# A change to a kernel

A Trainium2 kernel in raw Bass. Each change is traced through the code before it is run; then its result is given, and at the end why.

## The inputs

The reference program's inputs, by name, type and shape:

~~~text
x: float32 [32, 32, 512]
cond_128: float32 [32, 128]
fside_S_0: float32 [32]
L0_cond_weight: float32 [32, 8, 9]
L0_cond_c_weight: float32 [32, 128]
L0_ffn_gate_w: float32 [512, 8]
L0_ffn_up_w: float32 [512, 1024]
L0_ffn_down_w: float32 [1024, 512]
L0_ffn_fc1_w: float32 [512, 256]
L0_ffn_fc2_w: float32 [256, 512]
L0_ffn_expert_w: float32 [256, 256]
L0_ffn_ln_gamma: float32 [512]
L0_ffn_ln_beta: float32 [512]
L1_cond_W0: float32 [128, 128]
L1_cond_b0: float32 [128]
L1_cond_W1: float32 [128, 128]
L1_cond_b1: float32 [128]
L1_cond_W2: float32 [128, 8]
L1_cond_b2: float32 [8]
L1_cond_weight: float32 [8, 32, 32, 1]
L1_cond_bias_k: float32 [8, 32]
L1_ffn_W: float32 [512, 512]
L1_ffn_b: float32 [512]
L1_ffn_Wq: float32 [256, 512]
L1_ffn_Wk: float32 [256, 512]
L1_ffn_A: float32 [8, 16, 512]
L1_ffn_Bm: float32 [8, 512, 16]
~~~

## The kernel

This version passes the check below. Parts that the changes do not touch are left out, as marked.

~~~python
import math
from contextlib import ExitStack
import concourse.bass as bass
from concourse import mybir
F32 = mybir.dt.float32
F32R = mybir.dt.float32r
ALU = mybir.AluOpType
ACT = mybir.ActivationFunctionType
AX_X = mybir.AxisListType.X
P = 128
BANK = 512
def bass_adaln_ffn(
# ... lines 13 to 41 left out
):
    N, C, L = x.shape
    CD = cond_128.shape[1]
    INT = L0_ffn_up_w.shape[1]
    LAT = L0_ffn_fc1_w.shape[1]
    NE = L0_ffn_gate_w.shape[1]
    KT = L0_cond_weight.shape[2]
    CG = L0_cond_weight.shape[1]
    KE, CHID = L1_cond_W2.shape[1], L1_cond_W0.shape[1]
# ... lines 51 to 53 left out
    SPT = P // C
    TILES = N // SPT
    HALVES = 2
    TPH = TILES // HALVES
    NPH = N // HALVES
    TOKH = TPH * P
    PH = L // P
    IC = INT // P
    LC = LAT // P
    G = C // CG
    QW = E * DK
    HH = E * R // 2
    EH = E // 2
    QKW = QW + HH
    NWIN = 3
    PADK = KT // 2
# ... lines 70 to 72 left out
    NR = 3
    xt_dram = x.rearrange("(t s) c l -> (s c) t l", s=SPT)
    out_dram = out.rearrange("(t s) c l -> (s c) t l", s=SPT)
    with ExitStack() as ctx:
        def sb(name, shape, dt=F32, scope=ctx):
            return scope.enter_context(nc.sbuf_tensor(name, shape, dt))
        def sem(name):
            return ctx.enter_context(nc.semaphore(name))
        PS = ctx.enter_context(nc.psum_tensor("PS", [P, 8, BANK], F32))
        D = [PS[:, b, :] for b in range(4)]
        U = [PS[:, 4, :], PS[:, 5, :]]
        M = [PS[:, 6, :], PS[:, 7, :]]
        QK = [(U[0], U[1]), (M[0], M[1])]
        ident = sb("ident", [P, P])
        ones = sb("ones", [P, P])
        X = sb("X", [P, TILES, L])
        XS = sb("XS", [P, NPH, XW])
        wconv = sb("wconv", [P, NWIN, P])
# ... lines 91 to 94 left out
        fc_hi = sb("fc_hi", [P, PH, LAT], F32R)
# ... lines 96 to 98 left out
        gate = sb("gate", [P, PH, NE])
        gamma = sb("gamma", [P, L])
        rowb = sb("rowb", [P, L])
        B0 = sb("B0", [P, N * C])
        B1 = sb("B1", [P, N * C])
        BD = sb("BD", [P, TILES, P])
        H_hi = sb("H_hi", [P, PH, TOKH], F32R)
        H_lo = sb("H_lo", [P, PH, TOKH], F32R)
# ... lines 107 to 118 left out
        hw = sb("hw", [P, P])
        hwT_hi = sb("hwT_hi", [P, 2, P], F32R)
        hwT_lo = sb("hwT_lo", [P, 2, P], F32R)
        sm = sb("sm", [P, 2, 4, E])
        with ExitStack() as early:
            def se(name, shape):
                return sb(name, shape, F32, early)
            c_nat = se("c_nat", [N, CD])
# ... lines 127 to 138 stand in the diff
            W1 = se("W1", [CHID, CHID])
            W2 = se("W2", [CHID, KE])
            b0 = se("b0", [CHID, 1])
            b1 = se("b1", [CHID, 1])
            b2 = se("b2", [N, KE])
            h1 = se("h1", [CHID, N])
            h2 = se("h2", [CHID, N])
            att = se("att", [N, 4, KE])
            attT = se("attT", [KE, N])
            wk = se("wk", [KE, C, C])
            bk = se("bk", [KE, C])
# ... lines 150 to 155 left out
        with ExitStack() as raw:
            up_raw = sb("up_raw", [P, PH, INT], F32, raw)
            dn_raw = sb("dn_raw", [P, IC, L], F32, raw)
            fc_raw = sb("fc_raw", [P, PH, LAT], F32, raw)
            fc2 = sb("fc2", [P, LC, L], F32, raw)
        wT_hi = sb("wT_hi", [P, PH, L], F32R)
        wT_lo = sb("wT_lo", [P, PH, L], F32R)
        qkT_hi = sb("qkT_hi", [P, PH, 2, QKW], F32R)
        qkT_lo = sb("qkT_lo", [P, PH, 2, QKW], F32R)
        bT_hi = sb("bT_hi", [P, L], F32R)
        bT_lo = sb("bT_lo", [P, L], F32R)
        w_raw = XS[:].rearrange("p n w -> p (n w)")[:, 0:PH * L].rearrange("p (c l) -> p c l", c=PH)
        tflat = tf[:].rearrange("p a b c -> p (a b c)")
        a_raw = tflat[:, 0:L]
# ... lines 170 to 176 stand in the diff
        ld_fc = sem("ld_fc")
        ld_gate = sem("ld_gate")
        ld_dn = [sem(f"ld_dn{i}") for i in range(2)]
        ld_cond = sem("ld_cond")
        ld_gb = sem("ld_gb")
        ld_b = sem("ld_b")
        ld_w = sem("ld_w")
        ld_qk = sem("ld_qk")
# ... lines 185 to 197 stand in the diff
        s_exTp = sem("s_exTp")
        s_exT = sem("s_exT")
        s_E2p = sem("s_E2p")
# ... lines 201 to 213 left out
        s_BD = sem("s_BD")
# ... lines 215 to 218 left out
        s_fch = sem("s_fch")
# ... lines 220 to 224 left out
        s_wg = sem("s_wg")
        xs_v = sem("xs_v")
        xs_a = sem("xs_a")
# ... lines 228 to 253 left out
        s_x1 = sem("s_x1")
        s_xb = sem("s_xb")
        s_yp = sem("s_yp")
        s_yb = sem("s_yb")
        s_Yh = sem("s_Yh")
        s_Y = sem("s_Y")
        s_x1b = sem("s_x1b")
        s_qkp = sem("s_qkp")
# ... lines 262 to 268 left out
        s_hw = sem("s_hw")
        s_hwp = sem("s_hwp")
        s_hwh = sem("s_hwh")
        s_hwT = sem("s_hwT")
        s_res = sem("s_res")
# ... lines 274 to 280 stand in the diff
                return [((wT_hi if hi else wT_lo)[:, p, :], M[g % 2])]
            if what == "b":
                return [((bT_hi if hi else bT_lo)[:], M[g % 2])]
            t = qkT_hi if hi else qkT_lo
            if what == "qk":
# ... lines 286 to 291 stand in the diff
            h, c = divmod(i, IC)
            if c == IC - 1:
# ... lines 294 to 299 stand in the diff
            dst = XS[C * j:C * (j + 1), a * SPT:b * SPT, 1:1 + P]\
                .rearrange("p (t s) m -> p t s m", s=SPT)[:, :, s]
            if eng is nc.vector:
                return nc.vector.tensor_copy(dst, src)
# ... lines 304 to 323 stand in the diff
                sp.dma_start(qk_raw[:, i], w.rearrange("(c p) l -> p c l", p=P)).then_inc(ld_qk, 16)
            sp.wait_ge(s_conv, TILES)
            sp.dma_start(w_raw, L1_ffn_W.rearrange("(c p) l -> p c l", p=P)).then_inc(ld_w, 16)
            sp.wait_ge(s_gp, TILES)
            sp.wait_ge(s_H, TILES)
            sp.dma_start(a_raw, L1_ffn_A.rearrange("e r l -> (e r) l")).then_inc(ld_ab, 16)
            bv = L1_ffn_Bm.rearrange("e (c p) r -> p c e r", p=P)
            for c in range(PH):
                sp.dma_start(b_raw[:, c], bv[:, c]).then_inc(ld_ab, 16)
            sp.wait_ge(s_xb, TILES)
            sp.dma_start(rowb[:], L1_ffn_b.partition_broadcast(P)).then_inc(ld_b, 16)
            for T in range(TILES):
                sp.wait_ge(s_fin, T + 1)
                sp.dma_start(out_dram[:, T, :], X[:, T, :]).then_inc(s_out, 16)
            sp.wait_ge(s_out, 16 * TILES)
        @block.gpsimd
        def _(pool):
            nc.gpsimd.memset(ident[:], 0.0).then_inc(s_ident, 1)
            nc.gpsimd.memset(wc_pad[:], 0.0).then_inc(s_zero, 1)
# ... lines 343 to 356 stand in the diff
            nc.gpsimd.memset(BD[:], 0.0).then_inc(s_zero, 1)
            pool.wait_ge(s_fch, 1)
            nc.gpsimd.tensor_tensor(fc_lo[:], fc_raw[:], fc_hi[:].bitcast(F32), ALU.subtract).then_inc(s_fc, 1)
            for c in range(IC):
                pool.wait_ge(s_dnh, c + 1)
                nc.gpsimd.tensor_tensor(dn_lo[:, c, :], dn_raw[:, c, :], dn_hi[:, c, :].bitcast(F32),
# ... lines 363 to 370 stand in the diff
            def norm_scale(T):
                t = T % TPH
                pool.wait_ge(s_mv, T + 1)
                if T >= TPH:
                    pool.wait_ge(s_x1, T - TPH + 1)
                nc.gpsimd.tensor_scalar(ve[:, t:t + 1], mv[:, t, 1:2], EPS, 1.0, ALU.add, ALU.mult)\
# ... lines 377 to 379 left out
            def add_bias(h):
                for t in range(TPH):
                    T = h * TPH + t
                    pool.wait_ge(s_yp, T + 1)
                    nc.gpsimd.tensor_tensor(X[:, T, :], X[:, T, :], rowb[:], ALU.add).then_inc(s_x1b, 1)
            add_beta(0)
            add_beta(1)
            for T in range(TILES):
                norm_scale(T)
            pool.wait_ge(ld_b, 16)
            add_bias(0)
# ... lines 391 to 413 stand in the diff
            def split_dn(c):
                act.wait_ge(ld_dn[c // (IC // 2)], 16)
                nc.scalar.activation(dn_hi[:, c, :], dn_raw[:, c, :], ACT.Copy).then_inc(s_dnh, 1)
            def split_H(T):
                t = T % TPH
                act.wait_ge(s_tf, T + 1)
                nc.scalar.activation(H_hi[:, :, t * P:(t + 1) * P], tf[:, T % 2], ACT.Copy).then_inc(s_Hh, 1)
# ... lines 421 to 425 left out
            def up_split(i):
# ... lines 427 to 429 left out
                nc.scalar.activation(R_hi[:, i % NR], U[i % 2], ACT.Copy).then_inc(s_Rh, 1)
            def scale_rows(h):
                act.wait_ge(s_sbp, h + 1)
                nc.scalar.activation(sbc[:], M[0], ACT.Copy).then_inc(s_sb, 1)
            def lat_split(n):
                act.wait_ge(s_lats, n + 1)
                nc.scalar.activation(lat_hi[:, n % LC], M[(n + 1) % LC], ACT.Copy).then_inc(s_lath, 1)
            def group_split(g):
                act.wait_ge(s_wgp, g + 1)
# ... lines 439 to 451 stand in the diff
            split_up(0)
            split_H(0)
# ... lines 454 to 459 stand in the diff
            act.wait_ge(s_att, 3)
            nc.scalar.activation(att[:, 2, :], att[:, 1, :], ACT.Exp, accum_out=att[:, 3, 0:1]).then_inc(s_aexp, 1)
            split_H(2)
            split_up(2)
            for i in range(LC):
                act.wait_ge(s_E2p, i + 1)
                nc.scalar.activation(ex_hi[:, i, :], (D[3], M[1])[i], ACT.Copy).then_inc(s_E2h, 1)
# ... lines 467 to 472 left out
            for b in range(2):
                ag = D[b].rearrange("p (o t s) -> p s t o", t=TILES, s=SPT)
                for s in range(SPT):
                    last = nc.scalar.activation(BD[C * s:C * (s + 1), :, C * s + b * (C // 2):C * s + (b + 1) * (C // 2)],
                                                ag[0:C, s], ACT.Copy)
            last.then_inc(s_BD, 1)
            for i in range(2):
                act.wait_ge(s_B1p, i + 1)
                nc.scalar.activation(B1[:, i * BANK:(i + 1) * BANK], D[2 + i], ACT.Copy).then_inc(s_B1, 1)
            for h in range(HALVES):
# ... lines 483 to 500 stand in the diff
                for n in range(LC):
                    lat_split(h * LC + n)
# ... lines 503 to 505 left out
                for c in range(2, IC):
                    up_relu(i0 + c)
                    up_split(i0 + c)
                    if h == 0:
# ... lines 510 to 529 stand in the diff
                    act.wait_ge(s_pr, T)
                nc.scalar.activation(qs[:], QK[T % 2][0][:, 0:QW], ACT.Copy).then_inc(s_q, 1)
            def exp_scores(T):
                act.wait_ge(s_nmx, T + 1)
                nc.scalar.activation(sm[:, T % 2, 2, :], sm[:, T % 2, 0, :], ACT.Exp, scale=SCALE,
                                     bias=sm[:, T % 2, 1, 1:2], accum_out=sm[:, T % 2, 3, 0:1]).then_inc(s_e, 1)
            def hw_split(T):
                act.wait_ge(s_hwp, T + 1)
# ... lines 538 to 558 stand in the diff
                                        ALU.subtract).then_inc(s_up, 1)
            def add_ctx(T):
                dve.wait_ge(s_conv, T + 1)
                dve.wait_ge(s_B0, 2)
# ... lines 563 to 565 left out
                nc.vector.tensor_tensor(
                    tf[:, T % 2].rearrange("m p (n o) -> m n p o", o=C),
# ... lines 568 to 570 left out
            def split_H(T):
                t = T % TPH
                dve.wait_ge(s_Hh, T + 1)
                hs = slice(t * P, (t + 1) * P)
# ... lines 575 to 604 left out
            def group_split(g):
                dve.wait_ge(s_wgh, g + 1)
                for (lo, src), (hi, _) in zip(wg_dst(g, False), wg_dst(g, True)):
                    last = nc.vector.tensor_tensor(lo, src, hi.bitcast(F32), ALU.subtract)
                last.then_inc(s_wg, 1)
            def norm_stats(T):
                dve.wait_ge(s_ffn, T + 1)
                nc.vector.bn_stats(st6[:, T % 2], D[T % TPH]).then_inc(s_bn, 1)
                dve.wait_ge(s_bn, T + 1)
                if T >= TPH:
                    dve.wait_ge(s_ve, T - TPH + 1)
                nc.vector.bn_aggr(mv[:, T % TPH], st6[:, T % 2]).then_inc(s_mv, 1)
                dve.wait_ge(s_mv, T + 1)
                if T == 0:
                    dve.wait_ge(ld_gb, 32)
                nc.vector.scalar_tensor_tensor(D[T % TPH], D[T % TPH], mv[:, T % TPH, 0:1], gamma[:],
                                               ALU.subtract, ALU.mult).then_inc(s_cen, 1)
            def norm_apply(T):
                dve.wait_ge(s_rstd, T + 1)
                dve.wait_ge(s_cen, T + 1)
                dve.wait_ge(s_xb, T + 1)
                nc.vector.scalar_tensor_tensor(X[:, T, :], D[T % TPH], rstd[:, T % TPH:T % TPH + 1], X[:, T, :],
                                               ALU.mult, ALU.add).then_inc(s_x1, 1)
            nc.vector.memset(ones[:], 1.0).then_inc(s_ones, 1)
            dve.wait_ge(s_cTp, 1)
            nc.vector.tensor_copy(cT[:], M[0][:, 0:N]).then_inc(s_cT, 1)
# ... lines 631 to 658 stand in the diff
            add_ctx(1)
            split_up(1)
            split_H(1)
            dve.wait_ge(s_lgp, 1)
            nc.vector.tensor_tensor(att[:, 0, :], D[0][0:N, 0:KE], b2[:], ALU.add).then_inc(s_att, 1)
            dve.wait_ge(s_att, 1)
            nc.vector.reduce_max(att[:, 3, 1:2], att[:, 0, :], AX_X).then_inc(s_att, 1)
            dve.wait_ge(s_att, 2)
            nc.vector.tensor_scalar(att[:, 1, :], att[:, 0, :], att[:, 3, 1:2], None, ALU.subtract).then_inc(s_att, 1)
# ... lines 668 to 688 left out
            for h in range(HALVES):
# ... lines 690 to 720 left out
                for c in range(2, IC):
                    up_square(i0 + c)
# ... lines 723 to 745 stand in the diff
                nc.vector.tensor_tensor(pr[:], QK[T % 2][1][:, 0:QW], qs[:], ALU.mult).then_inc(s_pr, 1)
                dve.wait_ge(s_pr, T + 1)
                nc.vector.reduce_sum(s[:, 0, :], pr[:].rearrange("p (e d) -> p e d", e=E), AX_X).then_inc(s_sc, 1)
                dve.wait_ge(s_sc, T + 1)
                nc.vector.reduce_max(s[:, 1, 0:1], s[:, 0, :], AX_X).then_inc(s_mx, 1)
                dve.wait_ge(s_mx, T + 1)
                nc.vector.tensor_scalar(s[:, 1, 1:2], s[:, 1, 0:1], -SCALE, None, ALU.mult).then_inc(s_nmx, 1)
            def weigh(T):
                s = sm[:, T % 2]
                dve.wait_ge(s_e, T + 1)
                nc.vector.reciprocal(s[:, 3, 1:2], s[:, 3, 0:1]).then_inc(s_rc, 1)
                dve.wait_ge(s_rc, T + 1)
                if T:
                    dve.wait_ge(s_hwp, T)
                for a in range(2):
                    last = nc.vector.scalar_tensor_tensor(
                        hw[:, a * HH:(a + 1) * HH].rearrange("p (e r) -> p e r", e=EH),
                        QK[T % 2][a][:, QW:QKW].rearrange("p (e r) -> p e r", e=EH), s[:, 3, 1:2],
                        s[:, 2, a * EH:(a + 1) * EH].unsqueeze(2).broadcast_to([P, EH, R]), ALU.mult, ALU.mult)
                last.then_inc(s_hw, 1)
            def hw_split(T):
                dve.wait_ge(s_hwh, T + 1)
                nc.vector.tensor_tensor(hwT_lo[:, T % 2], QK[T % 2][0][:, 0:P], hwT_hi[:, T % 2].bitcast(F32),
                                        ALU.subtract).then_inc(s_hwT, 1)
            def finish(T):
# ... lines 771 to 794 stand in the diff
            def mm3(o, lh, ll, rh, rl, start, stop):
                nc.tensor.matmul(o, lh, rh, start=start, stop=False)
                nc.tensor.matmul(o, lh, rl, start=False, stop=False)
                return nc.tensor.matmul(o, ll, rh, start=False, stop=stop)
            def conv(T):
                if T >= 2:
                    pe.wait_ge(s_tf, T - 1)
                if T >= TPH:
                    pe.wait_ge(s_R, IC)
                for s in range(SPT):
                    for a in range(NWIN):
                        last = nc.tensor.matmul(U[T % 2][:, s * P:(s + 1) * P],
                                                XS[:, T % TPH * SPT + s, a:a + P], wconv[:, a],
                                                start=(a == 0), stop=(a == NWIN - 1))
                last.then_inc(s_conv, 1)
            def gate_logits(T):
                pe.wait_ge(s_tf, T + 1)
                if T == 0:
                    pe.wait_ge(ld_gate, 16)
                if T >= 2:
# ... lines 815 to 820 stand in the diff
                    last = nc.tensor.matmul(M[T % 2][:, 0:NE], tf[:, T % 2, p], gate[:, p],
                                            start=(p == 0), stop=(p == PH - 1))
                last.then_inc(s_gp, 1)
            def up(i):
                h, c = divmod(i, IC)
# ... lines 826 to 831 left out
                for p in range(PH):
                    last = mm3(U[i % 2], up_hi[:, c, p], up_lo[:, c, p], H_hi[:, p], H_lo[:, p],
                               p == 0, p == PH - 1)
                last.then_inc(s_upp, 1)
            def scale_rows(h):
                pe.wait_ge(s_diag, TPH * (h + 1))
                for t in range(TPH):
                    last = nc.tensor.matmul(M[0][:, t * P:(t + 1) * P], ones[:], sbc[:, t * P:(t + 1) * P],
                                            start=True, stop=True)
                last.then_inc(s_sbp, 1)
            def latent(n):
# ... lines 843 to 849 left out
                for p in range(PH):
                    last = mm3(M[(n + 1) % LC], fc_hi[:, p, c * P:(c + 1) * P], fc_lo[:, p, c * P:(c + 1) * P],
                               H_hi[:, p], H_lo[:, p], p == 0, p == PH - 1)
                last.then_inc(s_latp, 1)
            def down(i):
# ... lines 855 to 858 left out
                for t in range(TPH):
# ... lines 860 to 865 left out
                    ts = slice(t * P, (t + 1) * P)
                    last = mm3(D[t], R_hi[:, i % NR, ts], R_lo[:, i % NR, ts], dn_hi[:, c], dn_lo[:, c],
# ... lines 868 to 870 left out
                    elif t == TPH - 1:
                        last.then_inc(s_down, 1)
            def routed(h):
                pe.wait_ge(s_lat, LC * (h + 1))
                for t in range(TPH):
                    ts = slice(t * P, (t + 1) * P)
                    for c in range(LC):
                        mm3(D[t], lat_hi[:, c, ts], lat_lo[:, c, ts], ex_hi[:, c], ex_lo[:, c], False, False)
            def turn_group(g):
# ... lines 880 to 886 stand in the diff
                if what == "qk" and p == 0:
                    pe.wait_ge(ld_qk, 32)
                ps = slice(p * P, (p + 1) * P)
                src = {
                    "w": lambda k: w_raw[:, k, ps],
                    "qk": lambda k: qk_raw[:, k // LC, k % LC, ps],
                    "a": lambda k: a_raw[:, k * P:(k + 1) * P],
                    "b": lambda k: b_raw[:, k].rearrange("p e r -> p (e r)"),
                }[what]
# ... lines 896 to 916 stand in the diff
            conv(0)
# ... lines 918 to 923 stand in the diff
            for mc in range(LC):
                for lc in range(LC):
                    last = nc.tensor.transpose(D[2][:, mc * LAT + lc * P:mc * LAT + (lc + 1) * P],
                                               exraw[:, lc, mc * P:(mc + 1) * P], ident[:])
# ... lines 928 to 935 stand in the diff
            pe.wait_ge(ld_fc2, 16)
            for lc in range(LC):
                if lc:
                    pe.wait_ge(s_top, 2)
                for mc in range(LC):
                    last = nc.tensor.matmul((D[3], M[1])[lc], exT[:, mc, lc * P:(lc + 1) * P], fc2[:, mc],
                                            start=(mc == 0), stop=(mc == LC - 1))
                last.then_inc(s_E2p, 1)
# ... lines 944 to 949 left out
            for o in range(C):
                last = nc.tensor.matmul(D[o // (C // 2)][0:C, o % (C // 2) * N:(o % (C // 2) + 1) * N],
                                        wk[:, o], attT[:], start=True, stop=True)
            last.then_inc(s_AGp, 1)
# ... lines 954 to 956 left out
            for i in range(2):
                if i:
                    pe.wait_ge(s_E2, 1)
                nc.tensor.matmul(D[2 + i], ones[0:KE, :], pf1[:, i * BANK:(i + 1) * BANK], start=True, stop=True)\
# ... lines 961 to 968 stand in the diff
                            gate_logits(TPH + t - 1)
                    gate_logits(TILES - 1)
                up(h * IC)
                up(h * IC + 1)
                scale_rows(h)
                for n in range(LC):
                    latent(h * LC + n)
                for c in range(IC):
                    if c + 2 < IC:
                        up(h * IC + c + 2)
# ... lines 979 to 1040 stand in the diff
        'L1_cond_bias_k', 'L1_ffn_W', 'L1_ffn_b', 'L1_ffn_Wq', 'L1_ffn_Wk', 'L1_ffn_A', 'L1_ffn_Bm']
_OUTS = [((32, 32, 512), 'float32')]
def kernel(**inputs):
# ... lines 1044 to 1060 left out
~~~

## The check

Each version is built for the chip and then run in the instruction-level simulator with its race detector on. The run must end, and the outputs must be finite and agree with the reference within bounds. A version can fail by a data race, a semaphore race, a deadlock, NaN or inf, wrong values, a read of memory that it has not written, or a refusal by the build. The simulator fills memory that was never written with NaN and refuses most reads of bytes that still belong to an earlier tile.

## Change 1, to the kernel above

~~~diff
--- before.py
+++ after.py
@@ -127,12 +127,10 @@
             cw_nat = se("cw_nat", [C, CD])
             cT = se("cT", [CD, N])
             prod0 = se("prod0", [CD, N, C])
-            fside = se("fside", [1, C])
+            fsb = se("fsb", [P, C])
             wc_nat = se("wc_nat", [C, CG, KT])
-            WKW = 15
-            wc_pad = se("wc_pad", [P, CG, WKW])
-            blk = se("blk", [P, SPT, G])
-            gmask = se("gmask", [P, G])
+            wc_pad = se("wc_pad", [C, NWIN * PH + PH - 1, C])
+            gmask = se("gmask", [C, G])
             exraw = se("exraw", [P, LC, LAT])
             exT = se("exT", [P, LC, LAT])
             W0 = se("W0", [CD, CHID])
@@ -170,7 +168,7 @@
         b_raw = tflat[:, L:2 * L].rearrange("p (c e r) -> p c e r", c=PH, e=E)
         ld_c = sem("ld_c")
         ld_wc = sem("ld_wc")
-        ld_x = [sem(f"ld_x{i}") for i in range(TILES // 2)]
+        ld_x = [sem(f"ld_x{i}") for i in range(4)]
         ld_ex = sem("ld_ex")
         ld_fc2 = sem("ld_fc2")
         ld_up = [sem(f"ld_up{i}") for i in range(2)]
@@ -185,13 +183,13 @@
         ld_ab = sem("ld_ab")
         s_ones = sem("s_ones")
         s_ident = sem("s_ident")
-        s_blk = sem("s_blk")
         s_zero = sem("s_zero")
         s_gmask = sem("s_gmask")
         s_cTp = sem("s_cTp")
         s_cT = sem("s_cT")
         s_prod0 = sem("s_prod0")
         s_wcp = sem("s_wcp")
+        s_wcT = sem("s_wcT")
         s_wconv = sem("s_wconv")
         s_B0p = sem("s_B0p")
         s_B0 = sem("s_B0")
@@ -274,7 +272,8 @@
         s_fin = sem("s_fin")
         s_out = sem("s_out")
         block = ctx.enter_context(nc.Block())
-        wgroups = [("w", p) for p in range(PH)] + [("a", 0), ("b", 0)] + [("qk", p) for p in range(PH)]
+        wgroups = [("qk", p) for p in range(PH)] + [("w", p) for p in range(PH)] + [("a", 0), ("b", 0)]
+        GPC = 2
         def wg_dst(g, hi):
             what, p = wgroups[g]
             if what == "w":
@@ -286,6 +285,8 @@
                 return [(t[:, p, :, 0:QW], M[g % 2].rearrange("p (a q) -> p a q", a=2))]
             return [(t[:, :, a, QW:QKW],
                      M[g % 2].rearrange("p (c a q) -> p a c q", c=PH, a=2)[:, a]) for a in range(2)]
+        def mix_bank(T):
+            return (M[T] if T < 2 else D[T % TPH]).rearrange("p (c t) -> p c t", c=PH)
         def bcast_mid(ap, n):
             return ap.unsqueeze(1).broadcast_to([ap.shape[0], n, *ap.shape[1:]])
         def down_done(eng, i):
@@ -294,6 +295,13 @@
                 eng.wait_ge(s_ffn, TPH * (h + 1))
             else:
                 eng.wait_ge(s_down, h * (IC - 1) + c + 1)
+        XPARTS = [(0, 1), (1, 2), (2, TPH), (TPH, TILES)]
+        def phase_copies(eng, t0, t1):
+            for s in range(SPT):
+                for j in range(PH):
+                    if (PH * s + j < 10) == (eng is nc.vector):
+                        last = phase_copy(eng, s, j, t0, t1)
+            return last
         def phase_copy(eng, s, j, t0, t1):
             src = X[C * s:C * (s + 1), t0:t1, :].rearrange("p t (m j) -> p t m j", j=PH)[:, :, :, j]
             a, b = t0 % TPH, (t1 - 1) % TPH + 1
@@ -304,20 +312,25 @@
             return nc.scalar.activation(dst, src, ACT.Copy)
         @block.sync
         def _(sp):
-            for i in range(TPH // 2):
-                sp.dma_start(X[:, 2 * i:2 * i + 2, :], xt_dram[:, 2 * i:2 * i + 2, :]).then_inc(ld_x[i], 16)
-            sp.dma_start(exraw[:], L0_ffn_expert_w.rearrange("(c p) m -> p c m", p=P)).then_inc(ld_ex, 16)
+            def load_x(i):
+                t0, t1 = XPARTS[i]
+                sp.dma_start(X[:, t0:t1, :], xt_dram[:, t0:t1, :]).then_inc(ld_x[i], 16)
+            sp.dma_start(c_nat[:], cond_128).then_inc(ld_c, 16)
+            load_x(0)
+            load_x(1)
+            load_x(2)
+            for dst, src in ((W0, L1_cond_W0), (W1, L1_cond_W1), (W2, L1_cond_W2)):
+                sp.dma_start(dst[:], src).then_inc(ld_cond, 16)
             upv = L0_ffn_up_w.rearrange("(m p) i -> m p i", p=PH)
             sp.dma_start(up_raw[:, :, 0:INT // 2], upv[:, :, 0:INT // 2]).then_inc(ld_up[0], 16)
             sp.dma_start(fc2[:], L0_ffn_fc2_w.rearrange("(c p) l -> p c l", p=P)).then_inc(ld_fc2, 16)
+            sp.dma_start(fc_raw[:], L0_ffn_fc1_w.rearrange("(m p) i -> m p i", p=PH)).then_inc(ld_fc, 16)
             sp.dma_start(up_raw[:, :, INT // 2:INT], upv[:, :, INT // 2:INT]).then_inc(ld_up[1], 16)
-            sp.dma_start(fc_raw[:], L0_ffn_fc1_w.rearrange("(m p) i -> m p i", p=PH)).then_inc(ld_fc, 16)
             dnv = L0_ffn_down_w.rearrange("(c p) l -> p c l", p=P)
             for i in range(2):
                 cs = slice(i * IC // 2, (i + 1) * IC // 2)
                 sp.dma_start(dn_raw[:, cs, :], dnv[:, cs, :]).then_inc(ld_dn[i], 16)
-            for i in range(TPH // 2, TILES // 2):
-                sp.dma_start(X[:, 2 * i:2 * i + 2, :], xt_dram[:, 2 * i:2 * i + 2, :]).then_inc(ld_x[i], 16)
+            load_x(3)
             sp.dma_start(gamma[:], L0_ffn_ln_gamma.partition_broadcast(P)).then_inc(ld_gb, 16)
             sp.dma_start(rowb[:], L0_ffn_ln_beta.partition_broadcast(P)).then_inc(ld_gb, 16)
             for i, w in enumerate((L1_ffn_Wq, L1_ffn_Wk)):
@@ -343,14 +356,13 @@
             pool.wait_ge(s_ident, 1)
             nc.gpsimd.affine_select(out=ident[:], in_=ident[:], compare_op=ALU.not_equal, fill=1.0, base=0,
                                     pattern=[[-1, P]], channel_multiplier=1).then_inc(s_ident, 1)
-            nc.gpsimd.memset(blk[:], 1.0).then_inc(s_blk, 1)
-            pool.wait_ge(s_blk, 1)
-            pat = [[-C, SPT], [-CG, G]]
-            nc.gpsimd.affine_select(out=blk[:], in_=blk[:], compare_op=ALU.is_ge, fill=0.0, base=0,
-                                    pattern=pat, channel_multiplier=1).then_inc(s_blk, 1)
-            pool.wait_ge(s_blk, 2)
-            nc.gpsimd.affine_select(out=blk[:], in_=blk[:], compare_op=ALU.is_ge, fill=0.0, base=CG - 1,
-                                    pattern=[[C, SPT], [CG, G]], channel_multiplier=-1).then_inc(s_blk, 1)
+            nc.gpsimd.memset(gmask[:], 1.0).then_inc(s_gmask, 1)
+            pool.wait_ge(s_gmask, 1)
+            nc.gpsimd.affine_select(out=gmask[:], in_=gmask[:], compare_op=ALU.is_ge, fill=0.0, base=0,
+                                    pattern=[[-CG, G]], channel_multiplier=1).then_inc(s_gmask, 1)
+            pool.wait_ge(s_gmask, 2)
+            nc.gpsimd.affine_select(out=gmask[:], in_=gmask[:], compare_op=ALU.is_ge, fill=0.0, base=CG - 1,
+                                    pattern=[[CG, G]], channel_multiplier=-1).then_inc(s_gmask, 1)
             nc.gpsimd.memset(XS[:, :, 0:1], 0.0)
             nc.gpsimd.memset(XS[:, :, XW - 1:XW], 0.0).then_inc(s_zero, 1)
             nc.gpsimd.memset(nhalf[:], -0.5)
@@ -363,8 +375,8 @@
                                         ALU.subtract).then_inc(s_dn, 1)
             pool.wait_ge(ld_gb, 32)
             def add_beta(h):
-                pool.wait_ge(xs_v, (2, 3)[h])
-                pool.wait_ge(xs_a, (2, 3)[h])
+                pool.wait_ge(xs_v, (3, 4)[h])
+                pool.wait_ge(xs_a, (3, 4)[h])
                 for t in range(TPH):
                     T = h * TPH + t
                     nc.gpsimd.tensor_tensor(X[:, T, :], X[:, T, :], rowb[:], ALU.add).then_inc(s_xb, 1)
@@ -391,23 +403,19 @@
             add_bias(1)
         @block.scalar
         def _(act):
-            act.dma_start(c_nat[:], cond_128).then_inc(ld_c, 16)
             act.dma_start(cw_nat[:], L0_cond_c_weight).then_inc(ld_c, 16)
-            act.dma_start(fside[:], fside_S_0.rearrange("(a o) -> a o", a=1)).then_inc(ld_c, 16)
-            wcv = L0_cond_weight.rearrange("(g o) i k -> g i o k", g=G)
-            for g in range(G):
-                act.dma_start(wc_nat[CG * g:CG * (g + 1)], wcv[g]).then_inc(ld_wc, 16)
-            for dst, src in ((W0, L1_cond_W0), (W1, L1_cond_W1), (W2, L1_cond_W2), (bk, L1_cond_bias_k)):
-                act.dma_start(dst[:], src).then_inc(ld_cond, 16)
+            act.dma_start(wc_nat[:], L0_cond_weight).then_inc(ld_wc, 16)
+            act.dma_start(fsb[:], fside_S_0.partition_broadcast(P)).then_inc(ld_c, 16)
+            act.dma_start(gate[:], L0_ffn_gate_w.rearrange("(m p) e -> m p e", p=PH)).then_inc(ld_gate, 16)
+            act.dma_start(bk[:], L1_cond_bias_k).then_inc(ld_cond, 16)
             for dst, src in ((b0, L1_cond_b0), (b1, L1_cond_b1)):
                 act.dma_start(dst[:], src.rearrange("(p a) -> p a", a=1)).then_inc(ld_cond, 16)
             act.dma_start(b2[:], L1_cond_b2.partition_broadcast(N)).then_inc(ld_cond, 16)
             act.dma_start(wk[:], L1_cond_weight.rearrange("k o i a -> k o (i a)")).then_inc(ld_cond, 16)
-            act.dma_start(gate[:], L0_ffn_gate_w.rearrange("(m p) e -> m p e", p=PH)).then_inc(ld_gate, 16)
-            def shift_copies(t0, t1):
-                for j in range(PH):
-                    last = phase_copy(nc.scalar, SPT - 1, j, t0, t1)
-                last.then_inc(xs_a, 1)
+            act.dma_start(exraw[:], L0_ffn_expert_w.rearrange("(c p) m -> p c m", p=P)).then_inc(ld_ex, 16)
+            def shift_copies(i):
+                act.wait_ge(ld_x[i], 16)
+                phase_copies(nc.scalar, *XPARTS[i]).then_inc(xs_a, 1)
             def split_up(c):
                 act.wait_ge(ld_up[c // (IC // 2)], 16)
                 nc.scalar.activation(up_hi[:, c], up_raw[:, :, c * P:(c + 1) * P], ACT.Copy).then_inc(s_uph, 1)
@@ -439,13 +447,8 @@
                 for dst, src in wg_dst(g, True):
                     last = nc.scalar.activation(dst, src, ACT.Copy)
                 last.then_inc(s_wgh, 1)
-            act.wait_ge(ld_x[0], 16)
-            shift_copies(0, 2)
-            for i in range(2):
-                act.wait_ge(s_B0p, i + 1)
-                nc.scalar.activation(B0[:, i * BANK:(i + 1) * BANK], D[i], ACT.Copy).then_inc(s_B0, 1)
-            act.wait_ge(ld_x[1], 16)
-            shift_copies(2, 4)
+            for i in range(3):
+                shift_copies(i)
             act.wait_ge(ld_cond, 16 * 8)
             act.wait_ge(s_c1p, 1)
             nc.scalar.activation(h1[:], D[0][:, 0:N], ACT.Gelu, bias=b0[:, 0:1]).then_inc(s_c1, 1)
@@ -454,6 +457,8 @@
             act.wait_ge(s_c2p, 1)
             nc.scalar.activation(h2[:], D[1][:, 0:N], ACT.Gelu, bias=b1[:, 0:1]).then_inc(s_c2, 1)
             split_up(1)
+            act.wait_ge(ld_fc, 16)
+            nc.scalar.activation(fc_hi[:], fc_raw[:], ACT.Copy).then_inc(s_fch, 1)
             split_H(1)
             act.wait_ge(s_exTp, 1)
             nc.scalar.activation(exT[:].rearrange("p c m -> p (c m)"), D[2], ACT.Copy).then_inc(s_exT, 1)
@@ -483,18 +488,14 @@
                 if h:
                     for t in range(TPH):
                         split_H(h * TPH + t)
-                    for t in range(TPH):
-                        pass
                 i0 = h * IC
                 up_relu(i0)
                 up_split(i0)
                 if h == 0:
-                    act.wait_ge(ld_fc, 16)
-                    nc.scalar.activation(fc_hi[:], fc_raw[:], ACT.Copy).then_inc(s_fch, 1)
                     split_up(4)
                 up_relu(i0 + 1)
+                scale_rows(h)
                 up_split(i0 + 1)
-                scale_rows(h)
                 if h == 0:
                     split_dn(0)
                     split_up(5)
@@ -510,20 +511,16 @@
                         if c + 1 < IC:
                             split_dn(c + 1)
                         if c == 3:
-                            act.wait_ge(ld_x[2], 16)
-                            act.wait_ge(ld_x[3], 16)
                             act.wait_ge(s_conv, TPH)
-                            shift_copies(TPH, TILES)
+                            shift_copies(3)
                     else:
-                        group_split(c - 2)
-                if h:
-                    for g in range(IC - 2, len(wgroups)):
-                        group_split(g)
+                        for g in range(GPC * (c - 2), min(GPC * (c - 1), len(wgroups))):
+                            group_split(g)
             def y_split(T):
                 t = T % TPH
                 act.wait_ge(s_yb, T + 1)
                 nc.scalar.activation(H_hi[:, :, t * P:(t + 1) * P],
-                                     M[T % 2].rearrange("p (c t) -> p c t", c=PH), ACT.Copy).then_inc(s_Yh, 1)
+                                     mix_bank(T), ACT.Copy).then_inc(s_Yh, 1)
             def q_copy(T):
                 act.wait_ge(s_qkp, T + 1)
                 if T:
@@ -538,21 +535,19 @@
                 if T >= 2:
                     act.wait_ge(s_res, T - 1)
                 nc.scalar.activation(hwT_hi[:, T % 2], QK[T % 2][0][:, 0:P], ACT.Copy).then_inc(s_hwh, 1)
-            for h in range(HALVES):
-                for t in range(TPH):
-                    y_split(h * TPH + t)
-                for t in range(TPH):
-                    T = h * TPH + t
-                    q_copy(T)
-                    exp_scores(T)
-                    hw_split(T)
+            y_split(0)
+            y_split(1)
+            for T in range(TILES):
+                q_copy(T)
+                if T + 2 < TILES:
+                    y_split(T + 2)
+                exp_scores(T)
+                hw_split(T)
         @block.vector
         def _(dve):
-            def shift_copies(t0, t1):
-                for s in range(SPT - 1):
-                    for j in range(PH):
-                        last = phase_copy(nc.vector, s, j, t0, t1)
-                last.then_inc(xs_v, 1)
+            def shift_copies(i):
+                dve.wait_ge(ld_x[i], 16)
+                phase_copies(nc.vector, *XPARTS[i]).then_inc(xs_v, 1)
             def split_up(c):
                 dve.wait_ge(s_uph, c + 1)
                 nc.vector.tensor_tensor(up_lo[:, c], up_raw[:, :, c * P:(c + 1) * P], up_hi[:, c].bitcast(F32),
@@ -631,28 +626,24 @@
             dve.wait_ge(s_cT, 1)
             nc.vector.tensor_tensor(prod0[:], bcast_mid(M[0][:, N:N + C], N),
                                     cT[:].unsqueeze(2).broadcast_to([CD, N, C]), ALU.mult).then_inc(s_prod0, 1)
-            dve.wait_ge(s_prod0, 1)
+            dve.wait_ge(ld_wc, 16)
+            dve.wait_ge(s_zero, 1)
+            dve.wait_ge(s_gmask, 3)
+            nc.vector.tensor_tensor(
+                wc_pad[:, PH - 1:PH - 1 + KT, :].rearrange("p k (g i) -> p k g i", g=G),
+                wc_nat[:].rearrange("p i k -> p k i").unsqueeze(2).broadcast_to([C, KT, G, CG]),
+                gmask[:].unsqueeze(1).unsqueeze(3).broadcast_to([C, KT, G, CG]), ALU.mult).then_inc(s_wcp, 1)
+            shift_copies(0)
+            dve.wait_ge(s_wcT, 1)
+            nc.vector.tensor_copy(wconv[:].rearrange("p a q -> p (a q)"), M[1][:, 0:NWIN * P]).then_inc(s_wconv, 1)
+            shift_copies(1)
             dve.wait_ge(ld_c, 48)
-            nc.vector.tensor_tensor(prod0[0:1], prod0[0:1], bcast_mid(fside[:], N), ALU.add).then_inc(s_prod0, 1)
-            dve.wait_ge(ld_wc, 16 * G)
-            dve.wait_ge(s_zero, 1)
-            for j in range(PH):
-                e = 2 * PADK + j
-                nc.vector.tensor_copy(wc_pad[C * j:C * (j + 1), :, j:e + 1], wc_nat[:, :, ::-1]).then_inc(s_wcp, 1)
-            dve.wait_ge(s_blk, 3)
-            nc.vector.reduce_sum(gmask[:], blk[:].rearrange("p j g -> p g j"), AX_X).then_inc(s_gmask, 1)
-            dve.wait_ge(s_wcp, PH)
-            dve.wait_ge(s_gmask, 1)
-            for a in range(NWIN):
-                e = 2 * PADK - PH * a
-                nc.vector.tensor_tensor(
-                    wconv[:, a].rearrange("p (f g o) -> p f g o", f=PH, g=G),
-                    wc_pad[:, :, e:e + PH].rearrange("p o f -> p f o").unsqueeze(2).broadcast_to([P, PH, G, CG]),
-                    gmask[:].unsqueeze(1).unsqueeze(3).broadcast_to([P, PH, G, CG]), ALU.mult).then_inc(s_wconv, 1)
-            dve.wait_ge(ld_x[0], 16)
-            shift_copies(0, 2)
-            dve.wait_ge(ld_x[1], 16)
-            shift_copies(2, 4)
+            for i in range(2):
+                dve.wait_ge(s_B0p, i + 1)
+                nc.vector.tensor_tensor(B0[:, i * BANK:(i + 1) * BANK].rearrange("p (n o) -> p n o", o=C),
+                                        D[i].rearrange("p (n o) -> p n o", o=C), bcast_mid(fsb[:], BANK // C),
+                                        ALU.add).then_inc(s_B0, 1)
+            shift_copies(2)
             add_ctx(0)
             split_up(0)
             split_H(0)
@@ -723,23 +714,18 @@
                     up_split(i0 + c)
                     if h == 0:
                         if c == 3:
-                            dve.wait_ge(ld_x[2], 16)
-                            dve.wait_ge(ld_x[3], 16)
-                            shift_copies(TPH, TILES)
+                            shift_copies(3)
                     else:
-                        group_split(c - 2)
-                if h:
-                    for g in range(IC - 2, len(wgroups)):
-                        group_split(g)
+                        for g in range(GPC * (c - 2), min(GPC * (c - 1), len(wgroups))):
+                            group_split(g)
             def y_bias(T):
                 dve.wait_ge(s_yp, T + 1)
-                b = M[T % 2].rearrange("p (c t) -> p c t", c=PH)
+                b = mix_bank(T)
                 nc.vector.tensor_tensor(b, b, bcast_mid(B1[:, T * P:(T + 1) * P], PH), ALU.add).then_inc(s_yb, 1)
             def y_split(T):
                 hs = slice(T % TPH * P, (T % TPH + 1) * P)
                 dve.wait_ge(s_Yh, T + 1)
-                nc.vector.tensor_tensor(H_lo[:, :, hs], M[T % 2].rearrange("p (c t) -> p c t", c=PH),
-                                        H_hi[:, :, hs].bitcast(F32), ALU.subtract).then_inc(s_Y, 1)
+                nc.vector.tensor_tensor(H_lo[:, :, hs], mix_bank(T), H_hi[:, :, hs].bitcast(F32), ALU.subtract).then_inc(s_Y, 1)
             def scores(T):
                 s = sm[:, T % 2]
                 dve.wait_ge(s_q, T + 1)
@@ -771,24 +757,26 @@
                 dve.wait_ge(s_res, T + 1)
                 dve.wait_ge(s_x1b, T + 1)
                 nc.vector.tensor_tensor(X[:, T, :], D[T % TPH], X[:, T, :], ALU.add).then_inc(s_fin, 1)
-            for h in range(HALVES):
-                for t in range(TPH):
-                    T = h * TPH + t
-                    y_bias(T)
-                    if h == 0:
-                        norm_stats(TPH + t)
-                    elif t == 0:
-                        finish(T - 1)
-                    y_split(T)
-                    if h == 0:
-                        norm_apply(TPH + t)
-                for t in range(TPH):
-                    T = h * TPH + t
-                    scores(T)
-                    if t:
-                        finish(T - 1)
-                    weigh(T)
-                    hw_split(T)
+            y_bias(0)
+            y_split(0)
+            y_bias(1)
+            y_split(1)
+            for t in range(TPH):
+                norm_stats(TPH + t)
+                if t:
+                    norm_apply(TPH + t - 1)
+            norm_apply(TILES - 1)
+            for T in range(TILES):
+                scores(T)
+                if T + 2 < TILES:
+                    y_bias(T + 2)
+                    y_split(T + 2)
+                if T:
+                    hw_split(T - 1)
+                weigh(T)
+                if T:
+                    finish(T - 1)
+            hw_split(TILES - 1)
             finish(TILES - 1)
         @block.tensor
         def _(pe):
@@ -815,6 +803,8 @@
                     pe.wait_ge(s_top, T - 1)
                 if T == TPH:
                     pe.wait_ge(s_lat, LC)
+                if T == 1:
+                    pe.wait_ge(s_wconv, 1)
                 if T == 3:
                     pe.wait_ge(s_E2, 2)
                 for p in range(PH):
@@ -880,7 +870,7 @@
                 what, p = wgroups[g]
                 if g >= 2:
                     pe.wait_ge(s_wg, g - 1)
-                if g == 0:
+                if what == "w" and p == 0:
                     pe.wait_ge(ld_w, 16)
                 if what == "a":
                     pe.wait_ge(ld_ab, 16 * (1 + PH))
@@ -896,21 +886,63 @@
                 for k in range(PH):
                     last = nc.tensor.transpose(M[g % 2][:, k * P:(k + 1) * P], src(k), ident[:])
                 last.then_inc(s_wgp, 1)
+            def mix(T):
+                pe.wait_ge(s_x1, T + 1)
+                if T < 2:
+                    pe.wait_ge(s_wg, len(wgroups) - 1 + T)
+                elif T < TPH:
+                    pe.wait_ge(s_x1, TPH + T + 1)
+                else:
+                    pe.wait_ge(s_fin, T - TPH + 1)
+                for p in range(PH):
+                    last = nc.tensor.matmul(mix_bank(T)[:, p, :], X[:, T, p * P:(p + 1) * P], BD[:, T],
+                                            start=True, stop=True)
+                last.then_inc(s_yp, 1)
+            def qk(T):
+                ts = slice(T % TPH * P, (T % TPH + 1) * P)
+                pe.wait_ge(s_Y, T + 1)
+                if T >= 2:
+                    pe.wait_ge(s_hwT, T - 1)
+                for a in range(2):
+                    for p in range(PH):
+                        last = mm3(QK[T % 2][a][:, 0:QKW], H_hi[:, p, ts], H_lo[:, p, ts],
+                                   qkT_hi[:, p, a], qkT_lo[:, p, a], p == 0, p == PH - 1)
+                last.then_inc(s_qkp, 1)
+            def dense(T):
+                ts = slice(T % TPH * P, (T % TPH + 1) * P)
+                if T < 2:
+                    pe.wait_ge(s_x1, TPH + T + 1)
+                for p in range(PH):
+                    mm3(D[T % TPH], H_hi[:, p, ts], H_lo[:, p, ts], wT_hi[:, p], wT_lo[:, p], p == 0, False)
+            def turn_hw(T):
+                pe.wait_ge(s_hw, T + 1)
+                nc.tensor.transpose(QK[T % 2][0][:, 0:P], hw[:], ident[:]).then_inc(s_hwp, 1)
+            def combine(T):
+                pe.wait_ge(s_hwT, T + 1)
+                mm3(D[T % TPH], hwT_hi[:, T % 2], hwT_lo[:, T % 2], bT_hi[:], bT_lo[:], False, True)\
+                    .then_inc(s_res, 1)
             pe.wait_ge(s_ident, 2)
             pe.wait_ge(ld_c, 48)
             nc.tensor.transpose(M[0][:, 0:N], c_nat[:], ident[0:N, 0:N])
             nc.tensor.transpose(M[0][:, N:N + C], cw_nat[:], ident[0:C, 0:C]).then_inc(s_cTp, 1)
-            pe.wait_ge(s_cT, 1)
             pe.wait_ge(s_ones, 1)
-            pe.wait_ge(s_prod0, 2)
+            pe.wait_ge(s_prod0, 1)
             pf = prod0[:].rearrange("d n o -> d (n o)")
             for i in range(2):
                 nc.tensor.matmul(D[i], ones[:], pf[:, i * BANK:(i + 1) * BANK], start=True, stop=True)\
                     .then_inc(s_B0p, 1)
+            pe.wait_ge(s_wcp, 1)
+            for a in range(NWIN):
+                for p in range(PH):
+                    k0 = PH - 1 + PH * a - p
+                    last = nc.tensor.transpose(M[1][:, a * P + p * C:a * P + (p + 1) * C],
+                                               wc_pad[:, k0:k0 + PH, :].rearrange("p k c -> p (k c)"),
+                                               ident[0:C, 0:C])
+            last.then_inc(s_wcT, 1)
             pe.wait_ge(ld_cond, 16 * 8)
             pe.wait_ge(s_B0, 1)
             nc.tensor.matmul(D[0][:, 0:N], W0[:], cT[:], start=True, stop=True).then_inc(s_c1p, 1)
-            pe.wait_ge(s_wconv, NWIN)
+            pe.wait_ge(s_wconv, 1)
             pe.wait_ge(s_zero, 2)
             pe.wait_ge(xs_v, 1)
             pe.wait_ge(xs_a, 1)
@@ -918,6 +950,8 @@
             pe.wait_ge(s_c1, 1)
             pe.wait_ge(s_B0, 2)
             nc.tensor.matmul(D[1][:, 0:N], W1[:], h1[:], start=True, stop=True).then_inc(s_c2p, 1)
+            pe.wait_ge(xs_v, 2)
+            pe.wait_ge(xs_a, 2)
             conv(1)
             gate_logits(0)
             pe.wait_ge(ld_ex, 16)
@@ -928,8 +962,8 @@
             last.then_inc(s_exTp, 1)
             pe.wait_ge(s_c2, 1)
             nc.tensor.matmul(D[0][0:N, 0:KE], h2[:], W2[:], start=True, stop=True).then_inc(s_lgp, 1)
-            pe.wait_ge(xs_v, 2)
-            pe.wait_ge(xs_a, 2)
+            pe.wait_ge(xs_v, 3)
+            pe.wait_ge(xs_a, 3)
             conv(2)
             gate_logits(1)
             pe.wait_ge(s_exT, 1)
@@ -961,8 +995,8 @@
                     .then_inc(s_B1p, 1)
             for h in range(HALVES):
                 if h:
-                    pe.wait_ge(xs_v, 3)
-                    pe.wait_ge(xs_a, 3)
+                    pe.wait_ge(xs_v, 4)
+                    pe.wait_ge(xs_a, 4)
                     for t in range(TPH):
                         conv(TPH + t)
                         if t:
@@ -979,62 +1013,22 @@
                     down(h * IC + c)
                     if c == 0:
                         routed(h)
-                    if h and c >= 1 and c < IC - 1:
-                        turn_group(c - 1)
-                if h:
-                    for g in range(IC - 2, len(wgroups)):
-                        turn_group(g)
-            def mix(T):
-                pe.wait_ge(s_x1, T + 1)
-                if T >= 2:
-                    pe.wait_ge(s_Y, T - 1)
-                if T == 0:
-                    pe.wait_ge(s_BD, 1)
-                    pe.wait_ge(s_wg, len(wgroups))
-                if T == TPH:
-                    pe.wait_ge(s_hwT, TPH)
-                for p in range(PH):
-                    last = nc.tensor.matmul(M[T % 2][:, p * P:(p + 1) * P], X[:, T, p * P:(p + 1) * P], BD[:, T],
-                                            start=True, stop=True)
-                last.then_inc(s_yp, 1)
-            def qk(T):
-                ts = slice(T % TPH * P, (T % TPH + 1) * P)
-                pe.wait_ge(s_Y, T + 1)
-                if T % TPH in (1, ):
-                    pe.wait_ge(s_Y, T - T % TPH + TPH)
-                if T >= 2:
-                    pe.wait_ge(s_hwT, T - 1)
-                for a in range(2):
-                    for p in range(PH):
-                        last = mm3(QK[T % 2][a][:, 0:QKW], H_hi[:, p, ts], H_lo[:, p, ts],
-                                   qkT_hi[:, p, a], qkT_lo[:, p, a], p == 0, p == PH - 1)
-                last.then_inc(s_qkp, 1)
-            def dense(T):
-                ts = slice(T % TPH * P, (T % TPH + 1) * P)
-                if T < TPH:
-                    pe.wait_ge(s_x1, TPH + T + 1)
-                else:
-                    pe.wait_ge(s_fin, T - TPH + 1)
-                for p in range(PH):
-                    mm3(D[T % TPH], H_hi[:, p, ts], H_lo[:, p, ts], wT_hi[:, p], wT_lo[:, p], p == 0, False)
-            def turn_hw(T):
-                pe.wait_ge(s_hw, T + 1)
-                nc.tensor.transpose(QK[T % 2][0][:, 0:P], hw[:], ident[:]).then_inc(s_hwp, 1)
-            def combine(T):
-                pe.wait_ge(s_hwT, T + 1)
-                mm3(D[T % TPH], hwT_hi[:, T % 2], hwT_lo[:, T % 2], bT_hi[:], bT_lo[:], False, True)\
-                    .then_inc(s_res, 1)
-            for h in range(HALVES):
-                for t in range(TPH):
-                    mix(h * TPH + t)
-                for t in range(TPH):
-                    T = h * TPH + t
-                    qk(T)
-                    if t:
-                        combine(T - 1)
-                    dense(T)
-                    turn_hw(T)
-                combine(h * TPH + TPH - 1)
+                    if h:
+                        for g in range(GPC * c, min(GPC * (c + 1), len(wgroups))):
+                            turn_group(g)
+                    if h and c >= IC - 2:
+                        mix(c - IC + 2)
+            for T in range(TILES):
+                qk(T)
+                if T:
+                    turn_hw(T - 1)
+                dense(T)
+                if T:
+                    combine(T - 1)
+                if T + 2 < TILES:
+                    mix(T + 2)
+            turn_hw(TILES - 1)
+            combine(TILES - 1)
 _INS = ['x', 'cond_128', 'fside_S_0', 'L0_cond_weight', 'L0_cond_c_weight', 'L0_ffn_gate_w', 'L0_ffn_up_w',
         'L0_ffn_down_w', 'L0_ffn_fc1_w', 'L0_ffn_fc2_w', 'L0_ffn_expert_w', 'L0_ffn_ln_gamma', 'L0_ffn_ln_beta',
         'L1_cond_W0', 'L1_cond_b0', 'L1_cond_W1', 'L1_cond_b1', 'L1_cond_W2', 'L1_cond_b2', 'L1_cond_weight',
~~~

### Trace

1. Hunks in order.
- Early tensors: `fside` becomes `fsb [P,C]`, `wc_pad` becomes `[C,15,C]`, `gmask` becomes `[C,G]`, `blk` goes.
- Semaphores: `ld_x` has 4 entries, `s_blk` goes, `s_wcT` is new.
- `wgroups` puts qk first, `GPC = 2`, `mix_bank` is new (M[0], M[1], then D[T % 4]), as are `XPARTS` and `phase_copies`.
- SP and ACT: DMA order and issuing queue change.
- Pool: `gmask` is built with three `s_gmask` increments; `xs_v`/`xs_a` thresholds become 3 and 4.
- ACT: the B0 copy is removed, `fc_hi` is earlier, `scale_rows(h)` comes before `up_split(i0 + 1)`, groups go two per c, and a tile loop with `y_split(T + 2)` is new.
- DVE: new `wc_pad` product, `wconv` copy and B0 with `fsb`; new tile loop.
- PE: wconv transposes, `turn_group` two per c, `mix(0)`/`mix(1)` inside the down loop, new tile loop; the `s_BD` wait in `mix` is removed.

2. Sizes. `_OUTS` gives N=32, C=32, L=512, so SPT=4, TILES=8, TPH=4, PH=4. `wgroups` has 4+4+1+1 = 10 entries.

3. Do the DMA counts still match? `ld_c` gets c_nat from SP and cw_nat and fsb from ACT, 48 in all; its waits ask for 48, the full sum. `ld_cond` gets 3 from SP and bk, b0, b1, b2, wk from ACT, 8×16 = 128. Both are full totals, so no partial count can satisfy them.

4. Is the new wconv the old one? Old: partition block j, output phase f, tap k = 4a + j - f. New: `k0 = PH - 1 + PH * a - p`, row j of the transposed slice is padded index 3+4a-p+j, which is tap 4a+j-p with p=f. Last slice: a=2, p=0, k0=11, end 15, equal to the buffer's 15. First: a=0, p=3, k0=0. The mask is p-CG·g ≥ 0 and CG-1-p+CG·g ≥ 0, the right group. `wc_pad` is zeroed by Pool before `s_zero` 1, which DVE awaits, and `s_gmask` 3 is awaited too. PE waits `s_wcp`, and DVE waits `s_wcT` before reading M[1]. `gate_logits(1)`, which overwrites M[1], has `pe.wait_ge(s_wconv, 1)`.

5. B0: DVE waits `ld_c` 48 and `s_B0p`, then adds fsb to D[i]. The W0 matmul into D[0] waits `s_B0` 1, and the one into D[1] waits `s_B0` 2. Removing `pe.wait_ge(s_cT, 1)` leaves cT covered, since `s_prod0` comes from a DVE instruction issued after its own `s_cT` wait.

6. XS copies: 16 (s,j) pairs, 10 on DVE and 6 on ACT, to disjoint places. `conv(0)`, `conv(1)` and `conv(2)` wait for 1, 2, 3; the second half waits for 4. DVE's part 3 has no `s_conv` wait of its own, but its add_ctx(3) would have waited `s_conv` 4; that call is in lines left out. `add_beta` waits 3 and 4, so X is changed only after its copies.

7. Groups. PE runs groups 2c and 2c+1 after `down`; at c=0 `routed(h)` has waited `s_lat` 4 in half 1, so M[0] and M[1] are free. ACT and DVE take groups 2(c-2) upward from c=2, which covers 10 by c=6. `mix(0)` waits `s_wg` 9, which frees M[0] (group 8), and `mix(1)` waits 10 (group 9 in M[1]).

8. The removed `s_BD` wait: ACT writes BD before any group's hi split, and `s_wg` follows that split through `s_wgh`. The Trainium skill (PSUM page) states that the ScalarE queue is strict FIFO and that engine-attached increments fire on completion. That chain covers BD before `mix(0)`.

9. ACT `scale_rows(h)` before `up_split(i0 + 1)`: could DVE be waiting on `s_Rh` before it makes `s_diag`? The DVE lines 690 to 720 are left out, so this stays undecided.

10. The tile loops, first trip. Before them, `mix(0)` and `mix(1)` give `s_yp`=2; DVE and ACT finish y 0 and 1, so `s_Y`=2. DVE also runs norm_apply(4..7), giving `s_x1`=8.
- PE T=0: `qk(0)` (`s_qkp`=1), `dense(0)`, then `mix(2)` into D[2], whose waits `s_x1` 3 and 7 are met; `s_yp`=3.
- ACT T=0: `q_copy(0)`, then `y_split(2)` waits `s_yb` 3.
- DVE T=0: `scores(0)`, `y_bias(2)` waits `s_yp` 3, met, then `y_split(2)`; no `hw_split` because T is 0; `weigh(0)` waits `s_e` 1, which ACT gives. `s_hw`=1.

11. Second trip.
- PE T=1: `qk(1)` waits `s_Y` 2, met, `s_qkp`=2. `turn_hw(0)` waits `s_hw` 1, met, `s_hwp`=1. `dense(1)` runs. `combine(0)` has `pe.wait_ge(s_hwT, T + 1)`, that is `s_hwT` 1. Only after it comes `mix(3)`.
- ACT: `hw_split(0)` gives `s_hwh`=1; `q_copy(1)` gives `s_q`=2; `y_split(3)` then waits `s_yb` 4.
- DVE T=1: `scores(1)` passes. Next is `y_bias(T + 2)` = `y_bias(3)`, with `dve.wait_ge(s_yp, T + 1)`, that is `s_yp` 4. Only after it and `y_split(3)` comes `hw_split(0)`.

12. Is there another source for either count? `s_yp` is incremented once per `mix`: mix(0) to mix(2) make 3, and the fourth is `mix(3)`, queued behind `combine(0)`. `s_hwT` is incremented only by the `.then_inc(s_hwT, 1)` in DVE's `hw_split`; it is 0 here, because T=0 skips `hw_split` and the T=1 call lies behind `y_bias(3)`. PE waits for DVE's `hw_split(0)`, and DVE waits for PE's `mix(3)`. These waits sit in each engine's own program order and neither engine can go round its own.

13. Could the T=1 order be misread? The PE body is `qk(T)`, `turn_hw(T - 1)`, `dense(T)`, `combine(T - 1)`, `mix(T + 2)`. The DVE body is `scores(T)`, `y_bias(T + 2)`, `y_split(T + 2)`, `hw_split(T - 1)`, `weigh(T)`, `finish(T - 1)`. The cycle stands with T=1. ACT, stopped at `y_split(3)`, cannot break it.

14. Remaining places: `mix(4)` into D[0] waits `s_fin` 1, and `dense(4)` follows `s_Y` 5 through `qk(4)`, so bank reuse is guarded. H slot 0 is rewritten only after `mix(4)`, which follows `dense(0)` on PE.

15. Weighing: values and bank reuse appear sound where printed. The cycle between `combine(0)` and `y_bias(3)` does not depend on timing and is met on every schedule. Step 9, if it bit, would also be a hang. The forecast is that the run stops with PE at `s_hwT` ≥ 1 and DVE at `s_yp` ≥ 4.

Verdict before the run: it deadlocks (chance of passing: 3 in 100).

### Result

The version deadlocked.

~~~text
DeadlockException: Deadlock detected!
simulate(): machine quiescent with 24 timeline(s) still parked — deadlock:
  core 0 I-190: parked on SemWait { wait: SyncWait { sync_type: semaphore, id: 190, ant_name: Some("s_yp"), wait_mode: sem_ge_imm, wait_value: Some(4), wait_reg: None }, receive_overhead_ns: 35 }
  core 0 I-2048: parked on SemWait { wait: SyncWait { sync_type: semaphore, id: 206, ant_name: Some("s_hwT"), wait_mode: sem_ge_imm, wait_value: Some(1), wait_reg: None }, receive_overhead_ns: 29 }
  core 0 I-460: parked on SemWait { wait: SyncWait { sync_type: semaphore, id: 191, ant_name: Some("s_yb"), wait_mode: sem_ge_imm, wait_value: Some(4), wait_reg: None }, receive_overhead_ns: 8 }
[cut]
~~~

## Trying a fix

Steps 11 and 12 found it. In the message, which is cut, I-190 is DVE's `y_bias(3)` at `s_yp` 4, I-2048 is PE's `combine(0)` at `s_hwT` 1, and I-460 is ACT's `y_split(3)` at `s_yb` 4. DVE must run `hw_split(T - 1)` before `y_bias(T + 2)`.

~~~diff
--- before.py
+++ after.py
@@ -769,9 +769,9 @@
             for T in range(TILES):
                 scores(T)
+                if T:
+                    hw_split(T - 1)
                 if T + 2 < TILES:
                     y_bias(T + 2)
                     y_split(T + 2)
-                if T:
-                    hw_split(T - 1)
                 weigh(T)
                 if T:
~~~

`hw_split(T - 1)` needs `s_hwh` T, which ACT's `hw_split(T - 1)` gives ahead of `q_copy(T)`. It then releases `combine(T - 1)` and `mix(T + 2)`, whose `s_fin` T - 1 comes from DVE's preceding trip. Totals and buffers stay the same, and `hwT_lo` reuse follows `s_res`. The parked waits show that step 9 did not bite. A race in later trips, which have not yet run, is the remaining risk. Chance of passing: 88 in 100.

The patched version passed the check.

The pass confirms that the patch cures the fault in the simulator; the patched version was not run on a chip. The reading of I-190 above goes too far. The message names no engine, and Pool's `add_bias(0)` also waits for `s_yp` 4, at T = 3. Pool's block is written before ACT's and DVE's after it, so a number below ACT's I-460 fits Pool better. The cut message then does not show DVE's own wait. I-460 shows that `y_bias(3)` has not given `s_yb` 4, I-2048 shows PE held at `combine(0)`, and the printed DVE order closes the cycle. It keeps the change and adds no order beyond what PE's queue already requires. It gives up only the place of `y_bias(T + 2)` ahead of `hw_split(T - 1)`, which could not run at T = 1. Putting PE's `mix(T + 2)` ahead of `combine(T - 1)` would also break the cycle by the printed waits; it was not run.

## Why change 1 failed

The rule comes from the code: a wait must not need an increment that its own engine issues only later, directly or through other engines. Before the change, PE issued all four `mix` calls of a half before its first `qk`, and DVE ran all four `y_bias` calls before its first `scores`. A chip would hang too, since each engine has its own instruction stream and these counts have no other source.

The trace in hindsight. The forecast of a deadlock was right, and steps 11 and 12 decided it.

Step 9 rested on left-out DVE lines. The result settles it: the engines reached the tile loops, past `scale_rows(h)`. Step 6 leaned on an `add_ctx(3)` call that is not printed. The patched version keeps that place and passes with the race detector on, which settles it for the simulator only.

To carry over. When work for a later tile is moved ahead inside loops on several engines, write out each engine's order for the second trip as well as the first. Check that no wait needs an increment queued behind another engine's wait that only later work in the first engine's own order can meet.
